# Multi-head attention and token-shifted gated feed-forward, with normalisation between them

A Trainium2 kernel in raw Bass, and a series of changes to it. Each change is traced through the code, then its result is given.

Each engine runs its own program inside `nc.Block()`: a first batch, a `Fori` loop over the middle batches, and a last batch, each of `BLK` = `NG * NT` blocks. For every block `pe` computes scores, `dve` takes maxima, `pool` splits those maxima, group by group, into three bf16 parts that `sp` appends to the query rows, `act` takes exponentials into `pT`, and `pe` multiplies them by the values into `psO`. The projection, normalisation and feed-forward steps of the previous batch are slotted between blocks by the tables `PE_AT`, `ACT_AT` and `DVE_AT`. After the last batch a tail with the prefix `z_` finishes the work in two halves of `HALF` tiles, in PSUM banks that the batches no longer need. Order between engines, and most order between dependent steps of one engine, comes from explicit semaphore counts.

## The inputs

The reference program's inputs, by name, type and shape:

~~~text
L0_attn_x: float32 [4, 512, 128]
L0_attn_Wq: float32 [128, 128]
L0_attn_bq: float32 [128]
L0_attn_Wk: float32 [128, 128]
L0_attn_bk: float32 [128]
L0_attn_Wv: float32 [128, 128]
L0_attn_bv: float32 [128]
L0_attn_Wl: float32 [128, 128]
L0_attn_bl: float32 [128]
L0_attn_Wo: float32 [128, 128]
L0_attn_bo: float32 [128]
L0_ffn_W_r: float32 [128, 128]
L0_ffn_W_k: float32 [128, 128]
L0_ffn_W_v: float32 [128, 128]
L0_ffn_mu_r: float32 [128]
L0_ffn_mu_k: float32 [128]
~~~

## The kernel

This version passes the check below. Parts that the changes do not touch are left out, as marked.

~~~python
import concourse.bass as bass
from concourse import mybir
from contextlib import ExitStack
def sandwich_kernel(nc, x, Wq, bq, Wk, bk, Wv, bv, Wl, bl, Wo, bo, W_r, W_k, W_v, mu_r, mu_k, out):
    fp32 = mybir.dt.float32
    bf16 = mybir.dt.bfloat16
    u32 = mybir.dt.uint32
    ALU = mybir.AluOpType
    ACT = mybir.ActivationFunctionType
    AX = mybir.AxisListType
    ds = bass.ds
    NB, T, E = x.shape
    H = 16
    D = E // H
    P = 128
    NT = T // P
    GH = 4
    NG = H // GH
    BLK = NG * NT
    LEAD = 6
    PARTS = 3
    ROWS = PARTS * PARTS * D
    KEXP = ROWS + PARTS
    PAD = 64
    QUAD = 32
    SCALE = float(D) ** -0.5
    EPS = 1e-5
    MINUS_ONES = 0xBF80BF80
    ctx = ExitStack()
    with ctx:
        def sb(name, shape, dt=fp32):
            return ctx.enter_context(nc.sbuf_tensor(name, shape, dt))
        def pb(name, shape, dt=fp32):
            return ctx.enter_context(nc.psum_tensor(name, shape, dt))
        def sem(name):
            return ctx.enter_context(nc.semaphore(name))
        q_scr = nc.dram_tensor("q_scr", [NB, PARTS, D, H, T], bf16, kind="Internal").ap()
        k_scr = nc.dram_tensor("k_scr", [NB, PARTS, D, H, T], bf16, kind="Internal").ap()
# ... lines 39 to 41 left out
        WQ, WK, WV, WL, WO, WR, WKF, WVF = range(8)
        w_T = sb("w_T", [P, 5, E])
        T_WK, T_WV, T_WR, T_WKF, T_WVF = range(5)
        w_kl = sb("w_kl", [P, 2, E])
        vec = sb("vec", [P, 8])
        V_BQ, V_BK, V_BV, V_BL, V_MR, V_MK = range(6)
# ... lines 48 to 73 left out
        QS = [sb(f"QS{g}", [P, GH, T], bf16) for g in range(NG)]
        KS = [sb(f"KS{g}", [P, GH, T], bf16) for g in range(NG)]
# ... lines 76 to 78 left out
        MC = GH * NT
# ... lines 80 to 100 left out
        nb_1 = sb("nb_1", [P, NT])
        x1h = sb("x1h", [P, NT, E])
        xs = sb("xs", [P, 1 + T])
        dx = sb("dx", [P, T])
        xr = sb("xr", [P, T])
        xk = sb("xk", [P, T])
        krelu = sb("krelu", [P, T])
        kact = sb("kact", [P, T])
        er = sb("er", [P, NT * E])
        f_sb = sb("f_sb", [P, NT, E])
        st_f = sb("st_f", [P, NT, 6])
        mv_f = sb("mv_f", [P, NT, 2])
        ve_f = sb("ve_f", [P, NT])
        rs_f = sb("rs_f", [P, NT])
        nm_f = sb("nm_f", [P, NT])
        nb_f = sb("nb_f", [P, NT])
        zf = sb("zf", [P, NT, E])
        out_sb = sb("out_sb", [P, NT, E])
        w_mix = sb("w_mix", [P, 5, E])
# ... lines 120 to 164 left out
        LW = 1 + PARTS
# ... lines 166 to 200 left out
        x1T_tak = sem("x1T_tak")
        d_rdy = sem("d_rdy")
        xk_rdy = sem("xk_rdy")
        xr_rdy = sem("xr_rdy")
        kf_rdy = sem("kf_rdy")
        kf_tak = sem("kf_tak")
        ka_rdy = sem("ka_rdy")
        r_rdy = sem("r_rdy")
        r_tak = sem("r_tak")
        f_rdy = sem("f_rdy")
        f_tak = sem("f_tak")
        f_st = sem("f_st")
        f_ve = sem("f_ve")
        f_rs = sem("f_rs")
        f_nm = sem("f_nm")
        f_nb = sem("f_nb")
        f_z = sem("f_z")
        out_rdy = sem("out_rdy")
        out_wr = sem("out_wr")
        HALF = NT // 2
        z_w = sem("z_w")
        z_c = sem("z_c")
        z_o = sem("z_o")
        z_on = sem("z_on")
        z_rec = sem("z_rec")
        z_oq = sem("z_oq")
        z_oT = sem("z_oT")
        z_oTc = sem("z_oTc")
        z_yp = sem("z_yp")
        z_yst = sem("z_yst")
        z_yve = sem("z_yve")
        z_yrs = sem("z_yrs")
        z_x1 = sem("z_x1")
        z_1st = sem("z_1st")
        z_1ve = sem("z_1ve")
        z_1rs = sem("z_1rs")
        z_1h = sem("z_1h")
        z_xT = sem("z_xT")
        z_xs = sem("z_xs")
        z_r = sem("z_r")
        z_kf = sem("z_kf")
        z_er = sem("z_er")
        z_relu = sem("z_relu")
        z_ka = sem("z_ka")
        z_fp = sem("z_fp")
        z_f = sem("z_f")
        z_fst = sem("z_fst")
        z_fve = sem("z_fve")
        z_frs = sem("z_frs")
        z_fc = sem("z_fc")
        z_out = sem("z_out")
        z_wr = sem("z_wr")
        z_bank = {"on": (psA[:, 0, 0, :], psA[:, 0, 1, :]), "oT": (psA[:, 1, 0, :], psA[:, 1, 1, :]),
                  "y": (psB[:, 0, :], psB[:, 1, :]), "x1T": (psM[:, :], psO[:, :])}
        z_bank.update({"r": z_bank["on"], "kf": z_bank["oT"], "f": z_bank["y"]})
        def z_cols(u):
            return slice(HALF * P * u, HALF * P * (u + 1))
        def z_tiles(u):
            return range(HALF * u, HALF * (u + 1))
        JOBS = [("F", "on-1", on_tak, NG, 0), ("M", "m1", m_tak, NG, 2), ("F", "oT", oT_tak, 1, 0),
# ... lines 261 to 263 left out
                ("L", "m4", m_tak, NG, 5), ("N", "on2", on_tak, NG, 3)]
        PE_AT = {"on-1": (2, 1), "m1": (2, 4), "oT": (3, 0), "y": (3, 3), "on0": (5, 1), "m2": (6, 2),
                 "x1T": (8, 4), "on1": (9, 1), "m3": (10, 3), "r": (10, 4), "kf": (11, 3),
                 "f": (13, 0), "m4": (14, 3), "on2": (15, 0)}
        ACT_AT = {"o-1": (1, 1), "m1": (3, 0), "oT": (3, 1), "o0": (5, 0), "m2": (7, 0), "x1T": (9, 0),
                  "o1": (9, 0), "m3": (10, 1), "r": (11, 0), "kf": (12, 0), "o2": (13, 0),
                  "m4": (15, 0)}
        DVE_AT = {"on-1": (2, 0), "y": (3, 1), "y_stats0": (3, 1), "y_stats1": (3, 1), "on0": (5, 1),
                  "x1_stats0": (6, 1), "x1_stats1": (6, 1), "xr": (9, 1), "on1": (9, 1), "xk": (10, 1),
                  "f": (13, 1),
                  "f_stats0": (13, 1), "on2": (15, 0), "f_stats1": (15, 1)}
        JOBS.sort(key=lambda j: PE_AT[j[1]])
        def job_before(b, job, first, last):
            have = [j for j in JOBS if not (first and j[0] == "F") and not (last and j[0] == "L")]
            at = [j[1] for j in have].index(job)
            if not at:
                return (m_tak, 1) if first else (on_tak, b * NG - 1)
            _, _, taken, a, c = have[at - 1]
            return taken, b * a + c
        def later(n):
            return not isinstance(n, int) or n > 0
        TAIL = BLK - LEAD
        def score_bank(n, i, last):
            if last and n >= TAIL and i >= 2:
                return psA[:, 0, i - 2, :]
            return psB[:, i % 2, :]
        block = ctx.enter_context(nc.Block())
        @block.sync
        def _(sp):
            def load_x(b):
                sp.dma_start(x_all[:, b, :].rearrange("p (t c) -> p t c", t=NT),
                             x[b, :, :].rearrange("(t p) c -> p t c", p=P)).then_inc(s_xin[b], 16)
# ... lines 296 to 301 left out
            def write_part(b, i, scr, parts, made, written):
                sp.wait_ge(made, 2 * b + 2 if i == 0 else b + 1)
                sp.dma_start(scr[b, i, :, :, :].rearrange("d h n -> h d n"),
                             parts[:, b % 2, i, :]).then_inc(written[b], 16)
            def write_q(b, i):
                write_part(b, i, q_scr, qp, (q_tak, q_p1, q_p2)[i], q_wr)
            def write_k(b, i):
                write_part(b, i, k_scr, kp, (k_tak, k_p1, k_p2)[i], k_wr)
            def write_parts(b):
                for i in range(PARTS):
                    write_q(b, i)
                    write_k(b, i)
            def load_q(b, g):
                src = q_scr[ds(b, 1), :, :, GH * g:GH * (g + 1), :]
                sp.dma_start(QS[g][0:ROWS, :, :].rearrange("p h n -> p (h n)"),
                             src.rearrange("a i d h n -> (a i d) (h n)").unsqueeze(1)
                             .broadcast_to([PARTS * D, PARTS, GH * T])).then_inc(ld[g], 16)
            def load_k(b, g):
                src = k_scr[ds(b, 1), :, :, GH * g:GH * (g + 1), :]
# ... lines 321 to 324 left out
            def put_maxima(n, g):
                sp.wait_ge(m_tak, n + 1)
                sp.dma_start(QS[g][ROWS:KEXP, :, :].rearrange("p h n -> p (h n)"),
                             mmT[:, :]).then_inc(m_in, 16)
            def store(b):
                sp.wait_ge(out_rdy, b + 1)
                sp.dma_start(out[ds(b, 1), :, :].rearrange("a (t p) c -> (a p) t c", p=P),
                             out_sb[:, :, :]).then_inc(out_wr, 16)
# ... lines 333 to 354 left out
            def batch(b, first, last):
                for g in range(NG):
                    if g < NG - 1 or not last:
                        put_maxima(b * NG + (g + 1), (g + 1) % NG)
                    if not last:
                        sp.wait_ge(b_rdy, b * (BLK * GH) + GH * NT * (g + 1))
                        load_q(b + 1, g)
                        load_k(b + 1, g)
                if not first:
                    store(b - 1)
# ... lines 365 to 375 left out
        def _(pool):
            steps = [0]
            def link(ins):
                steps[0] += 1
                ins.then_inc(s_const, 1)
                pool.wait_ge(s_const, steps[0])
# ... lines 382 to 388 left out
            def copy(dst, src, free):
                return nc.gpsimd.tensor_tensor(dst, src, one[:, :].broadcast_to([P, free]), ALU.mult)
# ... lines 391 to 417 left out
            def v_group(b, g, first):
                if not first:
                    pool.wait_ge(pv_done, b * BLK + (NT * (g + 1) - BLK))
                v = v_st[:, ds(b, 1), :].rearrange("p a (t h d) -> p (a t) h d", t=NT, h=H)
                nc.gpsimd.tensor_tensor(Vg[:, g, :, :, 0:D], v[:, :, GH * g:GH * (g + 1), :],
                                        one[:, :].unsqueeze(2).unsqueeze(3).broadcast_to([P, NT, GH, D]),
                                        ALU.mult).then_inc(vg_rdy, 1)
            def split_maxima(n, g):
                pool.wait_ge(a_max, (n + 1) * (2 * NT))
                if later(n):
                    pool.wait_ge(m_rdy, n)
                m, r = mx[:, g % 2, :], mr[:, g % 2, :]
                copy(mm[:, 0:MC], m, MC).then_inc(m_p0, 1)
                pool.wait_ge(m_p0, n + 1)
                nc.gpsimd.tensor_tensor(r, m, mm[:, 0:MC], ALU.subtract).then_inc(m_r1, 1)
                pool.wait_ge(m_r1, n + 1)
                copy(mm[:, MC:2 * MC], r, MC).then_inc(m_p1, 1)
                pool.wait_ge(m_p1, n + 1)
                nc.gpsimd.tensor_tensor(mm[:, 2 * MC:3 * MC], r, mm[:, MC:2 * MC],
                                        ALU.subtract).then_inc(m_p2, 1)
            def pad(g):
                nc.gpsimd.memset(KS[g][PAD:KEXP, :, :].rearrange("p h n -> p (h n)").bitcast(u32),
                                 MINUS_ONES).then_inc(s_pad, 1)
                pool.wait_ge(s_pad, g + 1)
# ... lines 442 to 461 left out
            def batch(b, first, last):
                if not first:
                    v_group(b, NG - 1, False)
                split_maxima(b * NG + 1, 1)
                if not first:
                    scale_and_shift(b - 1, y_st, mv_y, ve_y, rs_y, nm_y, nb_y, y_ve, y_rs, y_nm, y_nb)
                    normalise_rows(b - 1, ysb, zy, rs_y, nb_y, y_nb, y_z, x1_rdy)
                split_maxima(b * NG + 2, 2)
                if not first:
                    add_x(b - 1)
                if not last:
                    v_group(b + 1, 0, False)
                if not first:
                    scale_and_shift(b - 1, x1_st, mv_1, ve_1, rs_1, nm_1, nb_1, x1_ve, x1_rs, x1_nm,
                                    x1_nb)
                    normalise_rows(b - 1, x1, x1h, rs_1, nb_1, x1_nb, x1_h, None)
                    subtract_previous(b - 1)
                if not last:
                    v_group(b + 1, 1, False)
                split_maxima(b * NG + 3, 3)
                if not first:
                    square(b - 1)
                if not last:
                    v_group(b + 1, 2, False)
                    split_maxima(b * NG + 4, 0)
                if not first:
                    finish(b - 1)
            def normalise_rows(e, src, dst, rs, nb, shifts, done, before):
                pool.wait_ge(shifts, e + 1)
                if before is not None and later(e):
                    pool.wait_ge(before, e)
# ... lines 493 to 497 left out
            def add_x(e):
                pool.wait_ge(y_z, e + 1)
                nc.gpsimd.tensor_tensor(x1[:, :, :].rearrange("p t c -> p (t c)"),
                                        x_all[:, ds(e, 1), :].rearrange("p a n -> p (a n)"),
                                        zy[:, :, :].rearrange("p t c -> p (t c)"),
                                        ALU.add).then_inc(x1_rdy, 1)
            def subtract_previous(e):
                pool.wait_ge(x1T_tak, e + 1)
                nc.gpsimd.tensor_tensor(dx[:, :], xs[:, 1:1 + T], xs[:, 0:T],
                                        ALU.subtract).then_inc(d_rdy, 1)
            def square(e):
                pool.wait_ge(kf_tak, e + 1)
                nc.gpsimd.tensor_tensor(kact[:, :], krelu[:, :], krelu[:, :],
                                        ALU.mult).then_inc(ka_rdy, 1)
            def finish(e):
                scale_and_shift(e, f_st, mv_f, ve_f, rs_f, nm_f, nb_f, f_ve, f_rs, f_nm, f_nb)
                normalise_rows(e, f_sb, zf, rs_f, nb_f, f_nb, f_z, out_rdy)
                pool.wait_ge(f_z, e + 1)
                if later(e):
                    pool.wait_ge(out_wr, e * 16)
                nc.gpsimd.tensor_tensor(out_sb[:, :, :], x1[:, :, :], zf[:, :, :],
                                        ALU.add).then_inc(out_rdy, 1)
            batch(0, True, False)
            with pool.Fori(1, NB - 1) as i:
                batch(i, False, False)
            batch(NB - 1, False, True)
            def z_rstd(u, stats, mv, ve, rs, v_sem, r_sem):
                h = slice(HALF * u, HALF * (u + 1))
                pool.wait_ge(stats, 2 * HALF * (u + 1))
                nc.gpsimd.tensor_tensor(ve[:, h], mv[:, h, 1], eps[:, h], ALU.add).then_inc(v_sem, 1)
                pool.wait_ge(v_sem, u + 1)
                nc.gpsimd.tensor_tensor(rs[:, h], ve[:, h], neghalf[:, h], ALU.pow).then_inc(r_sem, 1)
# ... lines 530 to 533 left out
            for u in range(2):
                pool.wait_ge(z_relu, u + 1)
                nc.gpsimd.tensor_tensor(kact[:, z_cols(u)], krelu[:, z_cols(u)], krelu[:, z_cols(u)],
                                        ALU.mult).then_inc(z_ka, 1)
            for u in range(2):
                z_rstd(u, z_fst, mv_f, ve_f, rs_f, z_fve, z_frs)
        @block.scalar
        def _(act):
            for i, w in ((WO, Wo), (WR, W_r), (WKF, W_k), (WVF, W_v)):
                act.dma_start(w_in[:, i, :], w[:, :]).then_inc(s_w[i], 16)
            act.wait_ge(s_wt, 5)
            nc.scalar.copy(w_T[:, 0:4, :].rearrange("p a n -> p (a n)"), psA[:, 0, 0, :])\
                .then_inc(s_wtc, 1)
            nc.scalar.activation(w_T[:, T_WVF, :], psA[:, 0, 1, 0:E], ACT.Identity,
                                 scale=0.5).then_inc(s_wtc, 1)
            def take_xT(b):
                act.wait_ge(xT_rdy, b + 1)
                if b >= 2:
                    act.wait_ge(v_rdy, b - 1)
                nc.scalar.copy(xhT[:, b % 2, :], psB[:, 0, :]).then_inc(xT_tak, 1)
            def take_parts(b, ps, full, parts, bias, ready, r1, taken, written):
                act.wait_ge(ready, b + 1)
                if b >= 1:
                    act.wait_ge(r1, b)
                if b >= 2:
                    act.wait_ge(written[b - 2], 16 * PARTS)
                nc.scalar.activation(full[:, :], ps[:, :], ACT.Identity, bias=bias).then_inc(taken, 1)
                nc.scalar.activation(parts[:, b % 2, 0, :], ps[:, :], ACT.Identity,
                                     bias=bias).then_inc(taken, 1)
            def take_q(b):
                take_parts(b, psO, qf, qp, vec[:, V_BQ:V_BQ + 1], q_rdy, q_r1, q_tak, q_wr)
            def take_k(b):
                take_parts(b, psM, kf, kp, b_kl[:, 0:1], k_rdy, k_r1, k_tak, k_wr)
            def second_part(b, rest, parts, r1, p1):
                act.wait_ge(r1, b + 1)
                nc.scalar.copy(parts[:, b % 2, 1, :], rest[:, :]).then_inc(p1, 1)
            def take_v(b):
                act.wait_ge(v_rdy, b + 1)
                nc.scalar.copy(v_st[:, b, :], psB[:, 1, :]).then_inc(v_tak, 1)
            take_xT(0)
            act.wait_ge(s_wkl, 2)
            nc.scalar.copy(w_kl[:, :, :].rearrange("p a n -> p (a n)"), psA[:, 1, 0, 0:2 * E])\
                .then_inc(s_wklc, 1)
            act.wait_ge(s_vec, 16 * 7)
            take_q(0)
            act.wait_ge(s_bklc, 2)
            take_k(0)
            take_v(0)
            def take_maxima(n, bank=psM_b):
                act.wait_ge(m_rdy, n + 1)
                if later(n):
                    act.wait_ge(m_in, n * 16)
                nc.scalar.copy(mmT[:, :], bank[0:PARTS * MC, 0:P]).then_inc(m_tak, 1)
            act.wait_ge(s_bo, 1)
            for t in range(NT):
                last = nc.scalar.copy(bout[:, t, :], psA[:, 1, 1, 0:E])
            last.then_inc(s_boc, 1)
            def take_first_maxima(_):
                take_maxima(0, psB[:, 0, :].bitcast(bf16))
            def second_q(b):
                second_part(b, qr, qp, q_r1, q_p1)
            def second_k(b):
                second_part(b, kr, kp, k_r1, k_p1)
# ... lines 597 to 602 left out
            def take_o(n):
                act.wait_ge(pv_done, (n + 1) * NT)
                if later(n):
                    act.wait_ge(on_rdy, n)
                nc.scalar.copy(o_sb[:, :], psO[:, :]).then_inc(o_tak, 1)
            def take_oT(e):
                act.wait_ge(oT_rdy, e + 1)
                nc.scalar.copy(oT[:, :], psM[:, :]).then_inc(oT_tak, 1)
            def take_x1T(e):
                act.wait_ge(x1T_rdy, e + 1)
                nc.scalar.copy(xs[:, 1:1 + T], psM[:, :]).then_inc(x1T_tak, 1)
            def take_kf(e):
                act.wait_ge(kf_rdy, e + 1)
                nc.scalar.activation(krelu[:, :], psM[:, :], ACT.Relu).then_inc(kf_tak, 1)
            def take_r(e):
                act.wait_ge(r_rdy, e + 1)
                nc.scalar.activation(er[:, :], psM[:, :], ACT.Tanh, scale=0.5).then_inc(r_tak, 1)
            def exponentials(b, n, i, last):
                act.wait_ge(b_rdy, b * (BLK * GH) + (n * GH + i + 1))
                if n >= 2 or later(b):
                    act.wait_ge(pv_done, b * BLK + (n - 1))
                nc.scalar.activation(pT[:, n % 2, i, :], score_bank(n, i, last), ACT.Exp,
                                     scale=SCALE).then_inc(e_rdy, 1)
            def batch(b, first, last):
                for n in range(BLK):
                    take_results(b, n, 0, first, last)
                    exponentials(b, n, 0, last)
                    exponentials(b, n, 1, last)
                    take_results(b, n, 1, first, last)
                    exponentials(b, n, 2, last)
                    exponentials(b, n, 3, last)
# ... lines 634 to 646 left out
                    take_x1T(b - 1)
                if "r" in here:
                    take_r(b - 1)
                if "kf" in here:
                    take_kf(b - 1)
            batch(0, True, False)
            with act.Fori(1, NB - 1) as i:
                batch(i, False, False)
            batch(NB - 1, False, True)
            for u in range(2):
                act.wait_ge(z_oT, u + 1)
                nc.scalar.copy(oT[:, z_cols(u)], z_bank["oT"][u][:, z_cols(u)]).then_inc(z_oTc, 1)
            def z_take_x1T(u):
                act.wait_ge(z_xT, u + 1)
                nc.scalar.copy(xs[:, 1 + HALF * P * u:1 + HALF * P * (u + 1)],
                               z_bank["x1T"][u][:, z_cols(u)]).then_inc(z_xs, 1)
            def z_take_r(u):
                act.wait_ge(z_r, u + 1)
                nc.scalar.activation(er[:, z_cols(u)], z_bank["r"][u][:, z_cols(u)], ACT.Tanh,
                                     scale=0.5).then_inc(z_er, 1)
            def z_take_k(u):
                act.wait_ge(z_kf, u + 1)
                nc.scalar.activation(krelu[:, z_cols(u)], z_bank["kf"][u][:, z_cols(u)],
                                     ACT.Relu).then_inc(z_relu, 1)
            z_take_x1T(0)
            z_take_r(0)
            z_take_x1T(1)
            z_take_k(0)
            z_take_r(1)
            z_take_k(1)
            for u in range(2):
                act.wait_ge(z_fst, 2 * HALF * (u + 1))
                for t in z_tiles(u):
                    last = nc.scalar.activation(zf[:, t, :], f_sb[:, t, :], ACT.Identity, scale=-1.0,
                                                bias=mv_f[:, t, 0:1])
                last.then_inc(z_fc, 1)
        @block.vector
        def _(dve):
            def tile_stats(src, st, s, tiles):
                for t in tiles:
                    nc.vector.bn_stats(st[:, t, :], src(t)).then_inc(s[0], 1)
            def stats(src, st, mv, s, left=range(NT)):
                tile_stats(src, st, s, left)
                dve.wait_ge(s[0], s[1] * (2 * NT) + NT)
                nc.vector.memset(idle[:, :], 0.0)
                for t in range(NT):
                    nc.vector.bn_aggr(mv[:, t, :], st[:, t, :]).then_inc(s[0], 1)
            def x_stats(b):
                dve.wait_ge(s_xin[b], 16)
                stats(lambda t: x_all[:, b, E * t:E * (t + 1)], st_x[:, b, :, :], mv_x[:, b, :, :], (x_st, b))
# ... lines 697 to 717 left out
            nc.vector.tensor_tensor(b_kl[:, 0:1], psA[:, 1, 1, 0:1], vec[:, V_BL:V_BL + 1],
                                    ALU.add).then_inc(s_bklc, 1)
            nc.vector.tensor_tensor(b_kl[:, 1:2], psA[:, 1, 1, 1:2], vec[:, V_BL:V_BL + 1],
                                    ALU.add).then_inc(s_bklc, 1)
            x_stats(1)
            split_first(qf, qr, qp, q_tak, q_r1, q_p1, q_p2)
            dve.wait_ge(s_bklc, 2)
            nc.vector.tensor_copy(bvl_wide[:, :], b_kl[:, 1:2].broadcast_to([P, P])).then_inc(s_wide, 1)
            split_first(kf, kr, kp, k_tak, k_r1, k_p1, k_p2)
            x_normalise(1)
# ... lines 728 to 738 left out
            def normalise(n, g, oq_read):
                dve.wait_ge(on_rdy, n + 1)
                o = psM[:, :].rearrange("p (t h c) -> p t h c", t=NT, h=GH)
                nc.vector.reciprocal(rsum[:, :, :], o[:, :, :, D]).then_inc(o_rec, 1)
                dve.wait_ge(o_rec, n + 1)
                if oq_read is not None:
                    dve.wait_ge(oT_rdy, oq_read)
                nc.vector.tensor_tensor(oq[:, :, GH * g:GH * (g + 1), :], o[:, :, :, 0:D],
                                        rsum[:, :, :].unsqueeze(3).broadcast_to([P, NT, GH, D]),
                                        ALU.mult).then_inc(on_tak, 1)
            for a in range(LEAD):
                for u in range(2):
                    maxima(a // GH, a, a // GH, a % GH, u, False)
            def take_y(e):
                dve.wait_ge(y_rdy, e + 1)
                nc.vector.tensor_tensor(ysb[:, :, :].rearrange("p t c -> p (t c)"), psM[:, :],
                                        bout[:, :, :].rearrange("p t c -> p (t c)"),
                                        ALU.add).then_inc(y_tak, 1)
                dve.wait_ge(y_tak, e + 1)
            def y_stats(e, first):
# ... lines 759 to 767 left out
                    tile_stats(src, st_1, to, range(HALF))
                else:
                    stats(src, st_1, mv_1, to, range(HALF, NT))
            def mix(e, dst, mu, s):
                dve.wait_ge(d_rdy, e + 1)
                nc.vector.scalar_tensor_tensor(out=dst[:, :], in0=dx[:, :], scalar=vec[:, mu:mu + 1],
                                               in1=xs[:, 0:T], op0=ALU.mult, op1=ALU.add).then_inc(s, 1)
            def take_f(e):
                dve.wait_ge(f_rdy, e + 1)
                dve.wait_ge(r_tak, e + 1)
                nc.vector.scalar_tensor_tensor(out=f_sb[:, :, :].rearrange("p t c -> p (t c)"),
                                               in0=er[:, :], scalar=one[:, :], in1=psM[:, :],
                                               op0=ALU.add, op1=ALU.mult).then_inc(f_tak, 1)
                dve.wait_ge(f_tak, e + 1)
            def f_stats(e, first):
                src, to = (lambda t: f_sb[:, t, :]), (f_st, e)
                if first:
                    tile_stats(src, st_f, to, range(HALF))
                else:
                    stats(src, st_f, mv_f, to, range(HALF, NT))
            def batch(b, first, last):
                for n in range(BLK):
                    ahead = n + LEAD
                    g, h = ahead // GH % NG, ahead % GH
                    for u in range(2):
                        if ahead < BLK or not last:
                            maxima(b * NG + ahead // GH, b * BLK + ahead, g, h, u,
                                   u == 0 and (ahead >= 2 * GH or not first))
                        after_maxima(b, n, u, first)
                    if last and n == BLK - LEAD:
                        last_weights()
            def last_weights():
                for i, (mu, w) in enumerate(((V_MR, T_WR), (V_MK, T_WKF))):
                    nc.vector.tensor_scalar(w_mix[:, 2 * i, :], w_T[:, w, :], vec[:, mu:mu + 1], None,
                                            ALU.mult).then_inc(z_w, 1)
                nc.vector.tensor_scalar(w_mix[:, 4, :], w_T[:, T_WVF, :], -1.0, None,
                                        ALU.mult).then_inc(z_w, 1)
                rows = (w_in[:, WO, :], bout[:, 0, :])
                for i in range(2):
                    nc.vector.bn_stats(st_w[:, i, :], rows[i]).then_inc(z_c, 1)
                dve.wait_ge(z_w, 3)
                for i, w in enumerate((T_WR, T_WKF)):
                    nc.vector.tensor_tensor(w_mix[:, 2 * i + 1, :], w_T[:, w, :], w_mix[:, 2 * i, :],
                                            ALU.subtract).then_inc(z_w, 1)
                dve.wait_ge(z_c, 2)
                for i in range(2):
                    nc.vector.bn_aggr(mv_w[:, i, :], st_w[:, i, :]).then_inc(z_c, 1)
                dve.wait_ge(z_c, 4)
                for i in range(2):
                    nc.vector.tensor_scalar(w_cen[:, i, :], rows[i], mv_w[:, i, 0:1], None,
                                            ALU.subtract).then_inc(z_c, 1)
            def after_maxima(b, n, u, first):
                here = [name for name in DVE_AT if DVE_AT[name] == (n, u)]
# ... lines 821 to 828 left out
                for half in range(2):
                    if f"y_stats{half}" in here:
                        y_stats(e, half == 0)
                    if f"x1_stats{half}" in here:
                        x1_stats(e, half == 0)
                if "xr" in here:
                    mix(e, xr, V_MR, xr_rdy)
                if "xk" in here:
                    mix(e, xk, V_MK, xk_rdy)
                if "f" in here:
                    take_f(e)
                for half in range(2):
                    if f"f_stats{half}" in here:
                        f_stats(e, half == 0)
            batch(0, True, False)
            with dve.Fori(1, NB - 1) as i:
                batch(i, False, False)
            batch(NB - 1, False, True)
            e = NB - 1
            def z_normalise(u):
                dve.wait_ge(z_on, u + 1)
                h = slice(HALF * u, HALF * (u + 1))
                o = z_bank["on"][u][:, z_cols(u)].rearrange("p (t h c) -> p t h c", t=HALF, h=GH)
                nc.vector.reciprocal(rsum[:, h, :], o[:, :, :, D]).then_inc(z_rec, 1)
                dve.wait_ge(z_rec, u + 1)
                nc.vector.tensor_tensor(oq[:, h, GH * (NG - 1):H, :], o[:, :, :, 0:D],
                                        rsum[:, h, :].unsqueeze(3).broadcast_to([P, HALF, GH, D]),
                                        ALU.mult).then_inc(z_oq, 1)
            def z_stats(u, src, st, mv, s):
                for t in z_tiles(u):
                    nc.vector.bn_stats(st[:, t, :], src(t)).then_inc(s, 1)
                dve.wait_ge(s, 2 * HALF * u + HALF)
                for t in z_tiles(u):
                    nc.vector.bn_aggr(mv[:, t, :], st[:, t, :]).then_inc(s, 1)
            def z_y(u):
                return lambda t: z_bank["y"][u][:, E * t:E * (t + 1)]
            def z_take_y(u):
                dve.wait_ge(z_yp, u + 1)
                z_stats(u, z_y(u), st_y, mv_y, z_yst)
            def z_scale_add(u, src, rs, other, dst, scales, done):
# ... lines 869 to 873 left out
                last.then_inc(done, 1)
            def z_take_x1(u):
                z_scale_add(u, z_y(u), rs_y, lambda t: x_all[:, e, E * t:E * (t + 1)], x1, z_yrs, z_x1)
                dve.wait_ge(z_x1, u + 1)
                z_stats(u, lambda t: x1[:, t, :], st_1, mv_1, z_1st)
            def z_write(u):
                dve.wait_ge(z_fc, u + 1)
                z_scale_add(u, lambda t: zf[:, t, :], rs_f, lambda t: x1[:, t, :], out_sb, z_frs, z_out)
            def z_normalise_x1(u):
                dve.wait_ge(z_1rs, u + 1)
                for t in z_tiles(u):
                    last = nc.vector.tensor_scalar(x1h[:, t, :], x1[:, t, :], mv_1[:, t, 0:1],
                                                   rs_1[:, t:t + 1], ALU.subtract, ALU.mult)
                last.then_inc(z_1h, 1)
            def z_take_f(u):
                dve.wait_ge(z_fp, u + 1)
                dve.wait_ge(z_er, u + 1)
                h = slice(HALF * u, HALF * (u + 1))
                nc.vector.scalar_tensor_tensor(out=f_sb[:, h, :].rearrange("p t c -> p (t c)"),
                                               in0=er[:, z_cols(u)], scalar=one[:, :],
                                               in1=z_bank["f"][u][:, z_cols(u)],
                                               op0=ALU.add, op1=ALU.mult).then_inc(z_f, 1)
                dve.wait_ge(z_f, u + 1)
                z_stats(u, lambda t: f_sb[:, t, :], st_f, mv_f, z_fst)
            dve.wait_ge(pv_done, NB * BLK)
            for u in range(2):
                nc.vector.tensor_copy(o_sb[:, z_cols(u)], psO[:, z_cols(u)]).then_inc(z_o, 1)
            z_normalise(0)
            z_normalise(1)
            for step in (z_take_y, z_take_x1, z_normalise_x1):
                step(0)
                step(1)
            z_take_f(0)
            z_take_f(1)
            dve.wait_ge(out_wr, 16 * (NB - 1))
            z_write(0)
            z_write(1)
        @block.tensor
        def _(pe):
            def keep_warm(count):
                for _ in range(count):
                    nc.tensor.matmul(psA[:, 1, 0, :], warm[:, 0:P], warm[:, :], start=True, stop=True)
# ... lines 916 to 918 left out
            for j, i in ((T_WK, WK), (T_WV, WV), (T_WR, WR), (T_WKF, WKF), (T_WVF, WVF)):
                pe.wait_ge(s_w[i], 16)
                nc.tensor.transpose(psA[:, 0, j // 4, E * (j % 4):E * (j % 4 + 1)], w_in[:, i, :],
                                    ident[:, :]).then_inc(s_wt, 1)
            def product_by_tile(lhs, rhs, ready):
                for t in range(NT):
                    last = nc.tensor.matmul(psM[:, E * t:E * (t + 1)], lhs[:, P * t:P * (t + 1)], rhs,
                                            start=True, stop=True)
                last.then_inc(ready, 1)
            def transposes(src, ready):
                for t in range(NT):
                    last = nc.tensor.transpose(psM[:, P * t:P * (t + 1)], src(t), ident[:, :])
                last.then_inc(ready, 1)
            def job_xT(e):
                pe.wait_ge(x_h, e + 1)
                for t in range(NT):
                    last = nc.tensor.transpose(psB[:, 0, P * t:P * (t + 1)], xh[:, e, t, :], ident[:, :])
                last.then_inc(xT_rdy, 1)
# ... lines 937 to 942 left out
            def job_k(e):
                if e:
                    pe.wait_ge(k_tak, 2 * e)
                nc.tensor.matmul(psM[:, :], w_kl[:, 0, :], xhT[:, e % 2, :], start=True, stop=True)\
                    .then_inc(k_rdy, 1)
# ... lines 948 to 954 left out
            def job_m(n, bank=psM_b):
                pe.wait_ge(m_p2, n + 1)
                nc.tensor.transpose(bank[:, 0:P], mm[:, :], ident_b[:, :]).then_inc(m_rdy, 1)
            def job_on(n):
                pe.wait_ge(o_tak, n + 1)
                transposes(lambda t: o_sb[:, P * t:P * (t + 1)], on_rdy)
            def job_oT(e):
                pe.wait_ge(on_tak, (e + 1) * NG)
                transposes(lambda t: oq[:, t, :, :].rearrange("p h d -> p (h d)"), oT_rdy)
            def job_y(e):
                pe.wait_ge(oT_tak, e + 1)
                product_by_tile(oT, w_in[:, WO, :], y_rdy)
            def job_x1T(e):
                pe.wait_ge(x1_h, e + 1)
                transposes(lambda t: x1h[:, t, :], x1T_rdy)
            def job_kf(e):
                pe.wait_ge(xk_rdy, e + 1)
                nc.tensor.matmul(psM[:, :], w_T[:, T_WKF, :], xk[:, :], start=True, stop=True)\
                    .then_inc(kf_rdy, 1)
            def job_r(e):
                pe.wait_ge(xr_rdy, e + 1)
                product_by_tile(xr, w_T[:, T_WR, :], r_rdy)
            def job_f(e):
                pe.wait_ge(ka_rdy, e + 1)
                product_by_tile(kact, w_T[:, T_WVF, :], f_rdy)
# ... lines 980 to 1037 left out
            LEAD_JOBS = {(0, 0): (("xT", 2), ("v", 1),),
# ... lines 1039 to 1057 left out
            def batch(b, first, last):
                def jobs(n, place):
                    for kind, name, _, _, _ in JOBS:
                        if PE_AT[name] == (n, place) and not (first and kind == "F") \
                                and not (last and kind == "L"):
                            pe.wait_ge(*job_before(b, name, first, last))
                            run_job(name)
                def run_job(name):
                    if name.startswith("on"):
                        job_on(b * NG + int(name[2:]))
                    elif name.startswith("m"):
                        job_m(b * NG + int(name[1:]))
                    else:
                        {"oT": job_oT, "y": job_y, "x1T": job_x1T, "r": job_r, "kf": job_kf,
                         "f": job_f}[name](b - 1)
                for n in range(BLK):
                    ahead = n + LEAD
                    def for_maxima(u, j):
                        if ahead < BLK or not last:
                            scores_for_maxima(b + ahead // BLK, b * BLK + ahead, ahead // GH % NG,
                                              ahead % GH, u, j)
                    def for_exponentials(i):
                        scores_for_exponentials(b, n, i, i > 1 or n > 0 or not first, last)
                    for_exponentials(0)
                    for_maxima(0, 0)
                    for_exponentials(1)
                    for_maxima(0, 1)
                    jobs(n, 0)
                    for_maxima(1, 0)
                    jobs(n, 1)
                    for_exponentials(2)
                    for_maxima(1, 1)
                    jobs(n, 2)
                    for_exponentials(3)
                    if first and n == 0:
                        pe.wait_ge(k_tak, 2 * NB)
                        pe.wait_ge(q_tak, 2 * NB)
                    jobs(n, 3)
                    if n or not first:
                        times_v_before(b, n, first)
                    jobs(n, 4)
# ... lines 1099 to 1108 left out
            times_v(e, BLK - 1, True)
            def z_transposes(u, bank, src, ready):
                for t in z_tiles(u):
                    last = nc.tensor.transpose(z_bank[bank][u][:, P * t:P * (t + 1)], src(t), ident[:, :])
                last.then_inc(ready, 1)
            def z_product_by_tile(u, bank, *terms, ready):
                for t in z_tiles(u):
                    for i, (lhs, rhs) in enumerate(terms):
                        last = nc.tensor.matmul(z_bank[bank][u][:, E * t:E * (t + 1)], lhs(t), rhs,
                                                start=(i == 0), stop=(i == len(terms) - 1))
                last.then_inc(ready, 1)
            for u in range(2):
                pe.wait_ge(z_o, u + 1)
                z_transposes(u, "on", lambda t: o_sb[:, P * t:P * (t + 1)], z_on)
            for u in range(2):
                pe.wait_ge(z_oq, u + 1)
                z_transposes(u, "oT", lambda t: oq[:, t, :, :].rearrange("p h d -> p (h d)"), z_oT)
            pe.wait_ge(z_c, 6)
            for u in range(2):
                pe.wait_ge(z_oTc, u + 1)
                z_product_by_tile(u, "y", (lambda t: oT[:, P * t:P * (t + 1)], w_cen[:, 0, :]),
                                  (lambda t: ones_row[:, :], w_cen[0:1, 1, :]), ready=z_yp)
            keep_warm(19)
            def z_x1T(u):
                pe.wait_ge(z_1h, u + 1)
                z_transposes(u, "x1T", lambda t: x1h[:, t, :], z_xT)
            def z_product_r(u):
                pe.wait_ge(z_xs, u + 1)
                z_product_by_tile(u, "r", (lambda t: xs[:, 1 + P * t:1 + P * (t + 1)], w_mix[:, 0, :]),
                                  (lambda t: xs[:, P * t:P * (t + 1)], w_mix[:, 1, :]), ready=z_r)
            def z_product_k(u):
                for i in range(2):
# ... lines 1141 to 1155 left out
_INS = ["x", "Wq", "bq", "Wk", "bk", "Wv", "bv", "Wl", "bl", "Wo", "bo"]
_FFN = ["W_r", "W_k", "W_v", "mu_r", "mu_k"]
def kernel(**inputs):
# ... lines 1159 to 1164 left out
    for name in ["L0_attn_" + n for n in _INS] + ["L0_ffn_" + n for n in _FFN]:
        a = _np.ascontiguousarray(inputs[name])
        arrays[f"in_{name}_dram"] = a
        args.append(nc.dram_tensor(f"in_{name}_dram", a.shape, _mybir.dt.from_np(a.dtype),
                                   kind="ExternalInput").ap())
    shape = inputs["L0_attn_x"].shape
    args.append(nc.dram_tensor("out_dram", shape, _mybir.dt.float32, kind="ExternalOutput").ap())
# ... lines 1172 to 1175 left out
~~~

## The check

Each version is built for the chip and then run in the instruction-level simulator with its race detector on. The run must end, and the outputs must be finite and agree with the reference within bounds. A version can fail by a data race (a PSUM bank conflict among them), a semaphore race, a deadlock, NaN or inf, wrong values, a read of memory that it has not written, or a refusal by the build. The simulator fills memory that was never written with NaN and refuses most reads of bytes that still belong to an earlier tile.

## Change 1, to the kernel above

~~~diff
--- before.py
+++ after.py
@@ -221,6 +221,7 @@
         z_w = sem("z_w")
         z_c = sem("z_c")
         z_o = sem("z_o")
+        z_oa = sem("z_oa")
         z_on = sem("z_on")
         z_rec = sem("z_rec")
         z_oq = sem("z_oq")
@@ -653,6 +654,8 @@
             with act.Fori(1, NB - 1) as i:
                 batch(i, False, False)
             batch(NB - 1, False, True)
+            act.wait_ge(pv_done, NB * BLK)
+            nc.scalar.copy(o_sb[:, z_cols(1)], psO[:, z_cols(1)]).then_inc(z_oa, 1)
             for u in range(2):
                 act.wait_ge(z_oT, u + 1)
                 nc.scalar.copy(oT[:, z_cols(u)], z_bank["oT"][u][:, z_cols(u)]).then_inc(z_oTc, 1)
@@ -896,8 +899,7 @@
                 dve.wait_ge(z_f, u + 1)
                 z_stats(u, lambda t: f_sb[:, t, :], st_f, mv_f, z_fst)
             dve.wait_ge(pv_done, NB * BLK)
-            for u in range(2):
-                nc.vector.tensor_copy(o_sb[:, z_cols(u)], psO[:, z_cols(u)]).then_inc(z_o, 1)
+            nc.vector.tensor_copy(o_sb[:, z_cols(0)], psO[:, z_cols(0)]).then_inc(z_o, 1)
             z_normalise(0)
             z_normalise(1)
             for step in (z_take_y, z_take_x1, z_normalise_x1):
@@ -1118,17 +1120,27 @@
                                                 start=(i == 0), stop=(i == len(terms) - 1))
                 last.then_inc(ready, 1)
             for u in range(2):
-                pe.wait_ge(z_o, u + 1)
+                pe.wait_ge((z_o, z_oa)[u], 1)
                 z_transposes(u, "on", lambda t: o_sb[:, P * t:P * (t + 1)], z_on)
+            pe.wait_ge(z_c, 6)
+            def z_bias_y(u):
+                nc.tensor.matmul(z_bank["y"][u][:, z_cols(u)], ones_row[:, :],
+                                 w_cen[0:1, 1, :].unsqueeze(1).broadcast_to([1, HALF, E]),
+                                 start=True, stop=False)
+            def z_product_y(u):
+                for t in z_tiles(u):
+                    last = nc.tensor.matmul(z_bank["y"][u][:, E * t:E * (t + 1)],
+                                            oT[:, P * t:P * (t + 1)], w_cen[:, 0, :],
+                                            start=False, stop=True)
+                last.then_inc(z_yp, 1)
             for u in range(2):
                 pe.wait_ge(z_oq, u + 1)
                 z_transposes(u, "oT", lambda t: oq[:, t, :, :].rearrange("p h d -> p (h d)"), z_oT)
-            pe.wait_ge(z_c, 6)
+                z_bias_y(u)
             for u in range(2):
                 pe.wait_ge(z_oTc, u + 1)
-                z_product_by_tile(u, "y", (lambda t: oT[:, P * t:P * (t + 1)], w_cen[:, 0, :]),
-                                  (lambda t: ones_row[:, :], w_cen[0:1, 1, :]), ready=z_yp)
-            keep_warm(19)
+                z_product_y(u)
+            keep_warm(15)
             def z_x1T(u):
                 pe.wait_ge(z_1h, u + 1)
                 z_transposes(u, "x1T", lambda t: x1h[:, t, :], z_xT)
~~~

The second half of the final `o_sb` copy moves from `dve` to `act` under a new semaphore `z_oa`, and the bias matmul for `z_bank["y"]` is issued before the products. Two things are to be checked: whether `psO` and `o_sb` are ordered across `act`, `dve` and `pe` by `pv_done`, `z_o` and `z_oa`, and whether each tile's `start=False` product in `z_product_y` adds onto the bias from `z_bias_y`.

`act` runs `act.wait_ge(pv_done, NB * BLK)` and copies `psO[:, z_cols(1)]`; `dve` runs the same wait and copies `psO[:, z_cols(0)]`. `z_o` and `z_oa` are awaited only by `pe`. The halves of `o_sb` are disjoint, and each set of transposes waits for its own copy.

The source is not split so cleanly. Four rows of `psA`, two of `psB`, `psM` and `psO`, each of 512 fp32 columns, fill the eight banks, so both halves of `psO` lie in one bank, on all partitions. The Trainium skill's page on PSUM states that two engines may not access one bank and quadrant together, two reads at disjoint columns included. One count of `pv_done` releases both reads, and nothing orders them: a race.

`z_bias_y` opens a group, but the first of two tiles in `z_product_y` ends it with `stop=True`, and the second arrives with `start=False`. On the chip the second tile still adds, since that page finds `last_mm` without effect. In the run the products come later: they wait on `z_oTc`, downstream of the racing copies.

Verdict: it fails with a data race.

Result: the version failed with a data race.

~~~text
PsumBankConflict: PSUM bank conflict (core 0): Activation READ(psO) and the earlier DVE READ(psO) both use PSUM bank 6, partitions 0-31, and nothing orders them: the earlier instruction is DVE instruction #325 and engine Activation is only synchronized with DVE instructions through #313. Two engines may not access one 2048-byte PSUM bank within the same 32-partition quadrant at the same time, reads included and whether or not their bytes overlap (here partitions 0-127 on DVE and 0-127 on Activation): the bank is one single-ported RAM per partition and the hardware does not arbitrate. On trn2 the NEFF runs to completion and NRT reports TRAINIUM_NC_ERROR_TYPE_PSUM_COLLISION (NRT_EXEC_COMPLETED_WITH_ERR, code 1004), a colliding read can return corrupted data and a colliding Activation or DVE write is mostly dropped; measured for every pairing of a PE write, an Activation read or write and a DVE read or write in one block, clean across quadrants and across banks. Order the two with a semaphore wait, or put them on different banks. (neuron-cc's scheduler fences such pairs, in a pass concourse does not run; Tile serializes the accesses to each PSUM bank.)
[cut]
~~~

## Change 2, to the kernel above

~~~diff
--- before.py
+++ after.py
@@ -221,6 +221,7 @@
         z_w = sem("z_w")
         z_c = sem("z_c")
         z_o = sem("z_o")
+        z_oa = sem("z_oa")
         z_on = sem("z_on")
         z_rec = sem("z_rec")
         z_oq = sem("z_oq")
@@ -1120,15 +1121,25 @@
             for u in range(2):
                 pe.wait_ge(z_o, u + 1)
                 z_transposes(u, "on", lambda t: o_sb[:, P * t:P * (t + 1)], z_on)
+            pe.wait_ge(z_c, 6)
+            def z_bias_y(u):
+                nc.tensor.matmul(z_bank["y"][u][:, z_cols(u)], ones_row[:, :],
+                                 w_cen[0:1, 1, :].unsqueeze(1).broadcast_to([1, HALF, E]),
+                                 start=True, stop=False)
+            def z_product_y(u):
+                for t in z_tiles(u):
+                    last = nc.tensor.matmul(z_bank["y"][u][:, E * t:E * (t + 1)],
+                                            oT[:, P * t:P * (t + 1)], w_cen[:, 0, :],
+                                            start=False, stop=(t == z_tiles(u)[-1]))
+                last.then_inc(z_yp, 1)
             for u in range(2):
                 pe.wait_ge(z_oq, u + 1)
                 z_transposes(u, "oT", lambda t: oq[:, t, :, :].rearrange("p h d -> p (h d)"), z_oT)
-            pe.wait_ge(z_c, 6)
+                z_bias_y(u)
             for u in range(2):
                 pe.wait_ge(z_oTc, u + 1)
-                z_product_by_tile(u, "y", (lambda t: oT[:, P * t:P * (t + 1)], w_cen[:, 0, :]),
-                                  (lambda t: ones_row[:, :], w_cen[0:1, 1, :]), ready=z_yp)
-            keep_warm(19)
+                z_product_y(u)
+            keep_warm(15)
             def z_x1T(u):
                 pe.wait_ge(z_1h, u + 1)
                 z_transposes(u, "x1T", lambda t: x1h[:, t, :], z_xT)
~~~

The bias term of the last batch's y product becomes one matmul per half, issued before the products, with `stop` set only on the last tile; a semaphore `z_oa` is declared. Two things are to be checked: whether both tiles of each `z_bank["y"]` bank hold bias plus product and may be read once `z_yp` rises, and whether `z_bias_y` writes `psB` only after `act` has finished reading it.

`z_bias_y(u)` writes `z_cols(u)` of `psB[:, u, :]`, 256 columns for two tiles, with `start=True, stop=False`. Its moving row `w_cen[0:1, 1, :]` is repeated `HALF` times and is ready at `z_c` 6: two `bn_stats`, two `bn_aggr`, two subtractions. The transposes issued in between go to `psA[:, 1, u, :]`, another bank, and each half has its own `psB` bank. Both products then find their bits set and add, and only the last one stops the group. The Trainium skill's page on TensorE states that matmuls complete in program order, so `z_yp` on the last product covers both tiles.

The last readers of `psB` before the tail are the exponentials of block 15 with `i` 0 and 1. Those with `i` 2 and 3 follow in `act`'s strict FIFO and read `psA[:, 0, 0, :]` and `psA[:, 0, 1, :]`, the `"on"` banks. The starting kernel already overwrites these banks behind `z_o`, which rises only after `pv_done` reaches `NB * BLK`. `z_bias_y` is issued after those transposes, so the same order covers the earlier `psB` reads. `z_oa` is idle.

Verdict: it passes the check.

Result: the version passed the check.

## Change 3, on top of change 2

~~~diff
--- before.py
+++ after.py
@@ -654,6 +654,8 @@
             with act.Fori(1, NB - 1) as i:
                 batch(i, False, False)
             batch(NB - 1, False, True)
+            act.wait_ge(pv_done, NB * BLK)
+            nc.scalar.copy(o_sb[:, z_cols(1)], psO[:, z_cols(1)]).then_inc(z_oa, 1)
             for u in range(2):
                 act.wait_ge(z_oT, u + 1)
                 nc.scalar.copy(oT[:, z_cols(u)], z_bank["oT"][u][:, z_cols(u)]).then_inc(z_oTc, 1)
@@ -1119,7 +1121,7 @@
                                                 start=(i == 0), stop=(i == len(terms) - 1))
                 last.then_inc(ready, 1)
             for u in range(2):
-                pe.wait_ge(z_o, u + 1)
+                pe.wait_ge((z_o, z_oa)[u], 1)
                 z_transposes(u, "on", lambda t: o_sb[:, P * t:P * (t + 1)], z_on)
             pe.wait_ge(z_c, 6)
             def z_bias_y(u):
@@ -1130,7 +1132,7 @@
                 for t in z_tiles(u):
                     last = nc.tensor.matmul(z_bank["y"][u][:, E * t:E * (t + 1)],
                                             oT[:, P * t:P * (t + 1)], w_cen[:, 0, :],
-                                            start=False, stop=(t == z_tiles(u)[-1]))
+                                            start=False, stop=True)
                 last.then_inc(z_yp, 1)
             for u in range(2):
                 pe.wait_ge(z_oq, u + 1)
~~~

An `act` copy of the second half of `psO` into `o_sb` is added, `pe` waits on `z_oa` for that half, and every product in `z_product_y` gets `stop=True`. Two things are to be checked: whether every write of `o_sb[:, z_cols(1)]` is ordered with the others and before the transposes that read it, and whether each `start=False, stop=True` product still accumulates onto the bias from `z_bias_y`.

`dve` still loops `for u in range(2)`, so its second pass copies `psO[:, z_cols(1)]` into `o_sb[:, z_cols(1)]` and raises `z_o` to 2. The new `act` copy has the same source and destination. Ahead of its copy each engine's tail waits only for `pv_done` at `NB * BLK`. `pe` waits for `z_o` at 1 and `z_oa` at 1, so nothing waits for the second increment of `z_o`.

The pair already collides at its source. `psO` is one of eight rows of 512 fp32 columns that fill the eight banks, so it is a single bank. The Trainium skill's page on PSUM forbids two engines in one bank and quadrant together, reads against reads included. `act`'s read and `dve`'s second read are released by the same count and unordered: a race. The two writes of `o_sb[:, z_cols(1)]` are unordered as well.

In `z_product_y` the first tile now carries `stop=True`, which ends the group of `z_bias_y`, and the second tile has `start=False`. On the chip that tile still adds, since `last_mm` has no effect there. The products lie behind `z_oTc`, after these copies.

Verdict: it fails with a data race.

Result: the version failed with a data race.

~~~text
PsumBankConflict: PSUM bank conflict (core 0): Activation READ(psO) and the earlier DVE READ(psO) both use PSUM bank 6, partitions 0-31, and nothing orders them: the earlier instruction is DVE instruction #326 and engine Activation is only synchronized with DVE instructions through #313. Two engines may not access one 2048-byte PSUM bank within the same 32-partition quadrant at the same time, reads included and whether or not their bytes overlap (here partitions 0-127 on DVE and 0-127 on Activation): the bank is one single-ported RAM per partition and the hardware does not arbitrate. On trn2 the NEFF runs to completion and NRT reports TRAINIUM_NC_ERROR_TYPE_PSUM_COLLISION (NRT_EXEC_COMPLETED_WITH_ERR, code 1004), a colliding read can return corrupted data and a colliding Activation or DVE write is mostly dropped; measured for every pairing of a PE write, an Activation read or write and a DVE read or write in one block, clean across quadrants and across banks. Order the two with a semaphore wait, or put them on different banks. (neuron-cc's scheduler fences such pairs, in a pass concourse does not run; Tile serializes the accesses to each PSUM bank.)
[cut]
~~~

## Change 4, to the kernel above

This one passes the check and is taken as given; later changes start from it.

~~~diff
--- before.py
+++ after.py
@@ -207,6 +207,8 @@
         ka_rdy = sem("ka_rdy")
         r_rdy = sem("r_rdy")
         r_tak = sem("r_tak")
+        r_add = sem("r_add")
+        r_rec = sem("r_rec")
         f_rdy = sem("f_rdy")
         f_tak = sem("f_tak")
         f_st = sem("f_st")
@@ -240,8 +242,10 @@
         z_r = sem("z_r")
         z_kf = sem("z_kf")
         z_er = sem("z_er")
+        z_add = sem("z_add")
         z_relu = sem("z_relu")
         z_ka = sem("z_ka")
+        z_gate = sem("z_gate")
         z_fp = sem("z_fp")
         z_f = sem("z_f")
         z_fst = sem("z_fst")
~~~

## Change 5, on top of change 4

~~~diff
--- before.py
+++ after.py
@@ -107,6 +107,7 @@
         krelu = sb("krelu", [P, T])
         kact = sb("kact", [P, T])
         er = sb("er", [P, NT * E])
+        rr = sb("rr", [P, NT * E])
         f_sb = sb("f_sb", [P, NT, E])
         st_f = sb("st_f", [P, NT, 6])
         mv_f = sb("mv_f", [P, NT, 2])
@@ -274,7 +275,7 @@
                   "m4": (15, 0)}
         DVE_AT = {"on-1": (2, 0), "y": (3, 1), "y_stats0": (3, 1), "y_stats1": (3, 1), "on0": (5, 1),
                   "x1_stats0": (6, 1), "x1_stats1": (6, 1), "xr": (9, 1), "on1": (9, 1), "xk": (10, 1),
-                  "f": (13, 1),
+                  "gate0": (11, 0), "gate1": (11, 0), "gate2": (11, 1), "gate3": (12, 1), "f": (13, 1),
                   "f_stats0": (13, 1), "on2": (15, 0), "f_stats1": (15, 1)}
         JOBS.sort(key=lambda j: PE_AT[j[1]])
         def job_before(b, job, first, last):
@@ -484,6 +485,7 @@
                     v_group(b + 1, 1, False)
                 split_maxima(b * NG + 3, 3)
                 if not first:
+                    add_one(b - 1)
                     square(b - 1)
                 if not last:
                     v_group(b + 1, 2, False)
@@ -509,6 +511,10 @@
                 pool.wait_ge(x1T_tak, e + 1)
                 nc.gpsimd.tensor_tensor(dx[:, :], xs[:, 1:1 + T], xs[:, 0:T],
                                         ALU.subtract).then_inc(d_rdy, 1)
+            def add_one(e):
+                pool.wait_ge(r_tak, e + 1)
+                nc.gpsimd.tensor_tensor(rr[:, :], er[:, :], one[:, :].broadcast_to([P, NT * E]),
+                                        ALU.add).then_inc(r_add, 1)
             def square(e):
                 pool.wait_ge(kf_tak, e + 1)
                 nc.gpsimd.tensor_tensor(kact[:, :], krelu[:, :], krelu[:, :],
@@ -548,8 +554,7 @@
             act.wait_ge(s_wt, 5)
             nc.scalar.copy(w_T[:, 0:4, :].rearrange("p a n -> p (a n)"), psA[:, 0, 0, :])\
                 .then_inc(s_wtc, 1)
-            nc.scalar.activation(w_T[:, T_WVF, :], psA[:, 0, 1, 0:E], ACT.Identity,
-                                 scale=0.5).then_inc(s_wtc, 1)
+            nc.scalar.copy(w_T[:, 4, :], psA[:, 0, 1, 0:E]).then_inc(s_wtc, 1)
             def take_xT(b):
                 act.wait_ge(xT_rdy, b + 1)
                 if b >= 2:
@@ -620,7 +625,7 @@
                 nc.scalar.activation(krelu[:, :], psM[:, :], ACT.Relu).then_inc(kf_tak, 1)
             def take_r(e):
                 act.wait_ge(r_rdy, e + 1)
-                nc.scalar.activation(er[:, :], psM[:, :], ACT.Tanh, scale=0.5).then_inc(r_tak, 1)
+                nc.scalar.activation(er[:, :], psM[:, :], ACT.Exp, scale=-1.0).then_inc(r_tak, 1)
             def exponentials(b, n, i, last):
                 act.wait_ge(b_rdy, b * (BLK * GH) + (n * GH + i + 1))
                 if n >= 2 or later(b):
@@ -666,8 +671,12 @@
                                z_bank["x1T"][u][:, z_cols(u)]).then_inc(z_xs, 1)
             def z_take_r(u):
                 act.wait_ge(z_r, u + 1)
-                nc.scalar.activation(er[:, z_cols(u)], z_bank["r"][u][:, z_cols(u)], ACT.Tanh,
-                                     scale=0.5).then_inc(z_er, 1)
+                nc.scalar.activation(er[:, z_cols(u)], z_bank["r"][u][:, z_cols(u)], ACT.Exp,
+                                     scale=-1.0).then_inc(z_er, 1)
+            def z_add_one(u):
+                act.wait_ge(z_er, u + 1)
+                nc.scalar.activation(rr[:, z_cols(u)], er[:, z_cols(u)], ACT.Identity,
+                                     bias=one[:, :]).then_inc(z_add, 1)
             def z_take_k(u):
                 act.wait_ge(z_kf, u + 1)
                 nc.scalar.activation(krelu[:, z_cols(u)], z_bank["kf"][u][:, z_cols(u)],
@@ -675,8 +684,10 @@
             z_take_x1T(0)
             z_take_r(0)
             z_take_x1T(1)
+            z_add_one(0)
             z_take_k(0)
             z_take_r(1)
+            z_add_one(1)
             z_take_k(1)
             for u in range(2):
                 act.wait_ge(z_fst, 2 * HALF * (u + 1))
@@ -789,6 +800,10 @@
                     tile_stats(src, st_f, to, range(HALF))
                 else:
                     stats(src, st_f, mv_f, to, range(HALF, NT))
+            def sigmoid_part(e, t):
+                dve.wait_ge(r_add, e + 1)
+                nc.vector.reciprocal(er[:, E * t:E * (t + 1)], rr[:, E * t:E * (t + 1)])\
+                    .then_inc(r_rec, 1)
             def batch(b, first, last):
                 for n in range(BLK):
                     ahead = n + LEAD
@@ -839,6 +854,9 @@
                     mix(e, xr, V_MR, xr_rdy)
                 if "xk" in here:
                     mix(e, xk, V_MK, xk_rdy)
+                for t in range(NT):
+                    if f"gate{t}" in here:
+                        sigmoid_part(e, t)
                 if "f" in here:
                     take_f(e)
                 for half in range(2):
@@ -889,14 +907,16 @@
                     last = nc.vector.tensor_scalar(x1h[:, t, :], x1[:, t, :], mv_1[:, t, 0:1],
                                                    rs_1[:, t:t + 1], ALU.subtract, ALU.mult)
                 last.then_inc(z_1h, 1)
+            def z_take_gate(u):
+                dve.wait_ge(z_add, u + 1)
+                nc.vector.reciprocal(er[:, z_cols(u)], rr[:, z_cols(u)]).then_inc(z_gate, 1)
             def z_take_f(u):
                 dve.wait_ge(z_fp, u + 1)
-                dve.wait_ge(z_er, u + 1)
+                dve.wait_ge(z_gate, u + 1)
                 h = slice(HALF * u, HALF * (u + 1))
-                nc.vector.scalar_tensor_tensor(out=f_sb[:, h, :].rearrange("p t c -> p (t c)"),
-                                               in0=er[:, z_cols(u)], scalar=one[:, :],
-                                               in1=z_bank["f"][u][:, z_cols(u)],
-                                               op0=ALU.add, op1=ALU.mult).then_inc(z_f, 1)
+                nc.vector.tensor_tensor(f_sb[:, h, :].rearrange("p t c -> p (t c)"),
+                                        z_bank["f"][u][:, z_cols(u)], er[:, z_cols(u)],
+                                        ALU.mult).then_inc(z_f, 1)
                 dve.wait_ge(z_f, u + 1)
                 z_stats(u, lambda t: f_sb[:, t, :], st_f, mv_f, z_fst)
             dve.wait_ge(pv_done, NB * BLK)
@@ -904,7 +924,7 @@
                 nc.vector.tensor_copy(o_sb[:, z_cols(u)], psO[:, z_cols(u)]).then_inc(z_o, 1)
             z_normalise(0)
             z_normalise(1)
-            for step in (z_take_y, z_take_x1, z_normalise_x1):
+            for step in (z_take_y, z_take_x1, z_normalise_x1, z_take_gate):
                 step(0)
                 step(1)
             z_take_f(0)
~~~

The gate is rebuilt as exponential, add one and reciprocal through a new buffer `rr`, replacing the tanh form, and the 0.5 scale on `w_T[:, T_WVF, :]` is dropped. Two things are to be checked: whether `take_f` and `z_take_f` both yield sigmoid times product from what `er` and `w_T` now hold, and whether the accesses to `er` by `take_r`, `add_one`, `sigmoid_part` and `take_f` are ordered by semaphores.

In the tail, `er` takes the exponential of the negated product, `z_add_one` adds one, and `z_take_gate` stores the reciprocal back in `er`. `z_take_f` waits on `z_gate` and multiplies, which is sigmoid times product with the unscaled `w_T`. `take_f` is unchanged: it still adds `one` to `er` and multiplies by `psM`, giving one plus sigmoid. That is a wrong value, seen only when outputs are compared after the run.

Inside a batch `take_r` writes `er` and raises `r_tak`, `add_one` waits for it and raises `r_add`, and `sigmoid_part` waits for `r_add`. Four reciprocals then overwrite `er`; `gate3`, at (12, 1), writes columns 384 to 511 and raises `r_rec`. No line waits on `r_rec`. `take_f`, at (13, 1), reads all 512 columns behind `f_rdy` and `r_tak`. `r_tak` precedes the reciprocals, and `f_rdy` follows `ka_rdy`, which comes from `square` on `krelu`.

The Trainium skill's page on VectorE states that issue order does not make a same-engine read after write safe. The read of `er` in `take_f` is therefore unordered with `gate3`'s write: a race, met in the first trip of the loop.

Verdict: it fails with a data race.

Result: the version failed with a data race.

~~~text
RaceCondition: Single-core race (core 0)
READ(er) without proper synchronization with prior op WRITE(er) which is DVE instruction #169, but this READ is only synchronized with DVE instructions through #168.
Prior Instruction I-2065 : DVE Reciprocal wait:S[r_add]>=R[DVE_DVE___fori_1837_i_snap_1840] out=[dt.float32@er_set+384:[[512, 128], [1, 128]]] in=[dt.float32@rr_set+384:[[512, 128], [1, 128]]]  update:S[r_rec]++1
[cut]
~~~
